# A change to a kernel

A Trainium2 kernel in raw Bass. Each change is traced through the code before it is run; then its result is given, and at the end why.

## The inputs

From the reference program:

~~~python
kernel_name = 'mk_adj_preln_d4_adj_r2_1ae990'
~~~

The reference program's inputs, by name, type and shape:

~~~text
x: float32 [1354, 256]
adj: int32 [1354, 1354]
L0_gnn_W: float32 [256, 256]
L1_gnn_W1: float32 [8, 256, 64]
L1_gnn_a1: float32 [8, 128]
L1_gnn_Wo: float32 [512, 256]
L1_gnn_ao: float32 [512]
L1_gnn_lin1_w: float32 [256, 512]
L1_gnn_lin1_b: float32 [512]
L1_gnn_lin2_w: float32 [512, 256]
L1_gnn_lin2_b: float32 [256]
L2_gnn_in_W: float32 [256, 256]
L2_gnn_in_b: float32 [256]
L2_gnn_out_W: float32 [256, 256]
L2_gnn_out_b: float32 [256]
L2_gnn_r_W: float32 [256, 768]
L2_gnn_r_b: float32 [256]
L2_gnn_z_W: float32 [256, 768]
L2_gnn_z_b: float32 [256]
L2_gnn_h_W: float32 [256, 768]
L2_gnn_h_b: float32 [256]
L2_gnn_o1_W: float32 [256, 256]
L2_gnn_o1_b: float32 [256]
L2_gnn_o2_W: float32 [256, 256]
L2_gnn_o2_b: float32 [256]
L3_gnn_W: float32 [256, 256]
L3_gnn_a: float32 [64]
L3_gnn_gamma: float32 [256]
L3_gnn_beta: float32 [256]
~~~

## The kernel

This version passes the check below. Parts that the changes do not touch are left out, as marked.

~~~python
import concourse.bass as bass
from concourse import mybir
from contextlib import ExitStack
F32 = mybir.dt.float32
F32R = mybir.dt.float32r
F16 = mybir.dt.float16
I32 = mybir.dt.int32
ALU = mybir.AluOpType
ACT = mybir.ActivationFunctionType
AX = mybir.AxisListType
RMAX = bass.bass_isa.ReduceOp.max
N, D = 1354, 256
NT = (N + 127) // 128
NP = NT * 128
TAIL = N - (NT - 1) * 128
CH = [(0, 512), (512, 512), (1024, NP - 1024)]
CHV = [(0, 512), (512, 512), (1024, N - 1024)]
class Scope:
    def __init__(self, nc, ctx, tag):
        self.nc, self.ctx, self.tag, self.sems = nc, ctx, tag, []
    def sb(self, name, shape, dt):
        return self.ctx.enter_context(self.nc.sbuf_tensor(f"{self.tag}_{name}", shape, dt))
    def ps(self, name, shape, dt):
        return self.ctx.enter_context(self.nc.psum_tensor(f"{self.tag}_{name}", shape, dt))
    def sem(self, name):
        self.sems.append(self.nc.alloc_semaphore(f"{self.tag}_{name}"))
        return self.sems[-1]
    def block(self):
        self.ctx.callback(self.clear)
        return self.ctx.enter_context(self.nc.Block())
    def clear(self):
        self.nc.clear_and_free_semaphores(self.sems)
        self.nc.all_engine_barrier()
class Chain:
    def __init__(self, eng, sem):
        self.eng, self.sem, self.n = eng, sem, 0
    def done(self, ins):
        self.n += 1
        ins.then_inc(self.sem, 1)
    def wait(self):
        self.eng.wait_ge(self.sem, self.n)
    def step(self, ins):
        self.done(ins)
        self.wait()
def load_graph(nc, g, x_dram, adj_dram):
    with ExitStack() as ctx:
        s = Scope(nc, ctx, "load")
        NS = 3
        stage = s.sb("stage", [128, NS, N], I32)
        tp8 = [s.ps(f"tp8_{i}", [128, 8, 128], F16) for i in range(2)]
        tp3 = [s.ps(f"tp3_{i}", [128, NT - 8, 128], F16) for i in range(2)]
        arrived = [s.sem(f"arrived{i}") for i in range(NS)]
        x_in, cleared, ident_ok, even_ok, odd_ok, pad_ok = (
            s.sem(k) for k in ("x_in", "cleared", "ident_ok", "even_ok", "odd_ok", "pad_ok"))
        few = s.sb("few", [128, 3], F32)
        deg = [s.ps(f"deg{i}", [128, 512], F32) for i in range(3)]
        one16 = s.sb("one16", [128, 128], F16)
        turned, out8, out3, deg_mm, v = (s.sem(k) for k in ("turned", "out8", "out3", "deg_mm", "v"))
        block = s.block()
        def rows(t):
            return 128 if t < NT - 1 else TAIL
        @block.sync
        def _(sp):
            for t in range(NT):
                if t >= NS:
                    u = t - NS
                    sp.wait_ge(even_ok if u % 2 == 0 else odd_ok, u // 2 + 1)
                sp.dma_start(stage[0:rows(t), t % NS, :],
                             adj_dram[t * 128:t * 128 + rows(t), :]).then_inc(arrived[t % NS], 16)
        @block.gpsimd
        def _(pool):
            fills = [(g.A[:, :, N:NP], 0.0), (g.A[64:128, NT - 1, 0:N], 0.0), (g.x[64:128, NT - 1, :], 0.0),
                     (g.ident[:, :], 0.0), (g.ident16[:, :], 0.0), (g.ones[:, :], 1.0), (one16[:, :], 1.0)]
            for n, (region, value) in enumerate(fills):
                pool.memset(region, value).then_inc(cleared, 1)
                pool.wait_ge(cleared, n + 1)
            for m in (g.ident, g.ident16):
                pool.affine_select(out=m[:, :], in_=m[:, :], compare_op=ALU.not_equal, fill=1.0, base=0,
                                   pattern=[[-1, 128]], channel_multiplier=1).then_inc(ident_ok, 1)
            pool.wait_ge(ident_ok, 2)
            pool.tensor_copy(g.A[:, NT - 1, N:NP], g.ident16[:, TAIL:128]).then_inc(pad_ok, 1)
# ... lines 82 to 87 left out
        def _(act):
# ... lines 89 to 91 left out
            act.dma_start(g.x[0:TAIL, NT - 1, :], x_dram[(NT - 1) * 128:N, :]).then_inc(x_in, 16)
            for r in range(NT):
                if r % 2 == 1:
                    convert(act, lambda o, i: act.activation(o, i, ACT.Copy), r, odd_ok)
                if r >= 1:
                    act.wait_ge(turned, r)
                    act.activation(g.AT[:, 8:NT, (r - 1) * 128:r * 128], tp3[(r - 1) % 2][:, :, :],
                                   ACT.Copy).then_inc(out3, 1)
            act.wait_ge(turned, NT)
            act.activation(g.AT[:, 8:NT, (NT - 1) * 128:NP], tp3[(NT - 1) % 2][:, :, :],
                           ACT.Copy).then_inc(out3, 1)
            act.wait_ge(x_in, 32)
        @block.vector
        def _(dve):
            for r in range(NT):
                if r % 2 == 0:
                    convert(dve, dve.tensor_copy, r, even_ok)
                if r >= 1:
                    dve.wait_ge(turned, r)
                    dve.tensor_copy(g.AT[:, 0:8, (r - 1) * 128:r * 128], tp8[(r - 1) % 2][:, :, :]).then_inc(out8, 1)
            dve.wait_ge(turned, NT)
            dve.tensor_copy(g.AT[:, 0:8, (NT - 1) * 128:NP], tp8[(NT - 1) % 2][:, :, :]).then_inc(out8, 1)
            c_ = Chain(dve, v)
            for c, (a, w) in enumerate(CHV):
                dve.wait_ge(deg_mm, c + 1)
                c_.done(dve.tensor_reduce(few[:, c:c + 1], deg[c][:, 0:w], axis=AX.X, op=ALU.min))
            c_.wait()
            c_.step(dve.tensor_reduce(g.fewest[:, :], few[:, :], axis=AX.X, op=ALU.min))
        @block.tensor
        def _(pe):
            pe.wait_ge(ident_ok, 2)
            pe.wait_ge(cleared, 7)
            pe.wait_ge(pad_ok, 1)
            for r in range(NT):
                pe.wait_ge(even_ok if r % 2 == 0 else odd_ok, r // 2 + 1)
                if r >= 2:
                    pe.wait_ge(out8, r - 1)
                    pe.wait_ge(out3, r - 1)
                for c in range(NT):
                    out = tp8[r % 2][:, c, :] if c < 8 else tp3[r % 2][:, c - 8, :]
                    mm = pe.transpose(out, g.A[:, r, c * 128:(c + 1) * 128], g.ident16[:, :])
                mm.then_inc(turned, 1)
            pe.wait_ge(out8, NT)
            pe.wait_ge(out3, NT)
            for c, (a, w) in enumerate(CHV):
                for t in range(NT):
                    mm = pe.matmul(deg[c][:, 0:w], one16[:, :], g.AT[:, t, a:a + w], start=t == 0, stop=t == NT - 1)
                mm.then_inc(deg_mm, 1)
def layernorm_relu(nc, g, tag):
    with ExitStack() as ctx:
        s = Scope(nc, ctx, tag)
        stats = s.sb("stats", [128, NT, 6], F32)
        mv = s.sb("mv", [128, NT, 2], F32)
        eps = s.sb("eps", [128, 1], F32)
        std, rstd, shift = (s.sb(k, [128, NT], F32) for k in ("std", "rstd", "shift"))
        h = s.sb("h", [128, NT, D], F32)
        tp = [s.ps(f"tp{i}", [128, 2, 256], F32) for i in range(3)]
        v, std_ok, scale_ok, h_ok, turned, out = (
            s.sem(k) for k in ("v", "std_ok", "scale_ok", "h_ok", "turned", "out"))
        pairs = [(a, min(2, NT - a)) for a in range(0, NT, 2)]
        block = s.block()
        @block.vector
        def _(dve):
            c = Chain(dve, v)
            c.done(dve.memset(eps[:, :], 1e-5))
            for t in range(NT):
                c.done(dve.bn_stats(stats[:, t, :], g.x[:, t, :]))
            c.wait()
            for t in range(NT):
                c.done(dve.bn_aggr(mv[:, t, :], stats[:, t, :]))
            c.wait()
            dve.wait_ge(std_ok, 1)
            c.step(dve.reciprocal(rstd[:, :], std[:, :]))
            dve.scalar_tensor_tensor(out=shift[:, :], in0=mv[:, :, 0], scalar=-1.0, in1=rstd[:, :],
                                     op0=ALU.mult, op1=ALU.mult).then_inc(scale_ok, 1)
            for n, (a, k) in enumerate(pairs):
                dve.wait_ge(turned, n + 1)
                dve.tensor_copy(g.hT[:, :, a * 128:(a + k) * 128], tp[n % 3][:, :, 0:k * 128]).then_inc(out, 1)
        @block.scalar
        def _(act):
            act.wait_ge(v, 1 + 2 * NT)
            act.activation(std[:, :], mv[:, :, 1], ACT.Sqrt, bias=eps[:, 0:1]).then_inc(std_ok, 1)
            act.wait_ge(scale_ok, 1)
            for t in range(NT):
                act.activation(h[:, t, :], g.x[:, t, :], ACT.Relu, bias=shift[:, t:t + 1],
                               scale=rstd[:, t:t + 1]).then_inc(h_ok, 1)
        @block.tensor
        def _(pe):
            for n, (a, k) in enumerate(pairs):
                if n >= 3:
                    pe.wait_ge(out, n - 2)
                pe.wait_ge(h_ok, a + k)
                for q in range(k):
                    for f in range(2):
                        mm = pe.transpose(tp[n % 3][:, f, q * 128:(q + 1) * 128],
# ... lines 187 to 196 stand in the diff
        norm_row = s.sb("norm_row", [128, NP], F32)
        diag = s.sb("diag", [128, NT, 128], F16)
        den = s.sb("den", [128, 2, NP], F32)
        sim = s.sb("sim", [128, 2, NP], F32)
        sqT = sim
# ... lines 202 to 219 stand in the diff
                    pe.wait_ge(whT_out, n - 2)
                for k in range(2):
                    mm = pe.matmul(bank[n % 3][:, 0:w], wT[:, k, m * 128:(m + 1) * 128], g.hT[:, k, a:a + w],
                                   start=k == 0, stop=k == 1)
                mm.then_inc(whT_mm, 1)
            for t in range(NT):
                if t >= 3:
                    pe.wait_ge(wh_out, t - 2)
                    pe.wait_ge(nsq_ok, t - 2)
                for k in range(2):
                    mm = pe.matmul(bank[3 + t % 3][:, 0:D], g.hT[:, k, t * 128:(t + 1) * 128], wT[:, k, :],
                                   start=k == 0, stop=k == 1)
                mm.then_inc(wh_mm, 1)
            pe.wait_ge(whT_out, 6)
            pe.wait_ge(sq_ok, 2)
            for c, (a, w) in enumerate(CH):
                for k in range(2):
                    mm = pe.matmul(bank[c][:, 0:w], g.ones[:, :], sqT[:, k, a:a + w], start=k == 0, stop=k == 1)
                mm.then_inc(nb_mm, 1)
            pe.wait_ge(norm_ok, 4)
            pe.wait_ge(wh_out, NT)
            pe.wait_ge(nsq_ok, NT)
            for t in range(NT):
                for c, (a, w) in enumerate(CH):
                    n = 3 * t + c
                    if n >= 6:
                        pe.wait_ge(dot_used, n - 5)
                    for k in range(2):
                        mm = pe.matmul(bank[n % 6][:, 0:w], whT[:, k, t * 128:(t + 1) * 128], whT[:, k, a:a + w],
                                       start=k == 0, stop=k == 1)
                    mm.then_inc(dot_mm, 1)
            pe.wait_ge(dot_used, 3 * NT)
            for r in range(NT):
                if r >= 8:
                    pe.wait_ge(agg_out, r - 7)
                for t in range(NT):
                    pe.wait_ge(probs_ok, t + 1)
                    mm = pe.matmul(bank[r % 8][:, 0:D + 1], probs[:, t, r * 128:(r + 1) * 128], wh[:, t, :],
                                   start=t == 0, stop=t == NT - 1)
                mm.then_inc(agg_mm, 1)
        @block.scalar
        def _(act):
            for n, (m, c) in enumerate(blocks):
                a, w = CH[c]
                act.wait_ge(whT_mm, n + 1)
                act.activation(whT[:, m, a:a + w], bank[n % 3][:, 0:w], ACT.Copy).then_inc(whT_out, 1)
            for t in range(NT):
                act.wait_ge(wh_out, t + 1)
                act.activation(probs[:, t, 0:D], bank[3 + t % 3][:, 0:D], ACT.Square,
                               accum_out=nsq[:, t:t + 1]).then_inc(nsq_ok, 1)
            act.wait_ge(nsq_ok, NT)
            act.activation(norm[:, :], nsq[:, :], ACT.Sqrt).then_inc(norm_ok, 1)
            for c, (a, w) in enumerate(CH):
                act.wait_ge(nb_mm, c + 1)
                act.activation(norm_row[:, a:a + w], bank[c][:, 0:w], ACT.Sqrt).then_inc(norm_ok, 1)
            for t in range(NT):
                act.wait_ge(dot_used, 3 * t + 3)
                act.activation(sim[:, t % 2, :], sim[:, t % 2, :], ACT.Exp).then_inc(exp_ok, 1)
        @block.gpsimd
        def _(pool):
            for m in range(2):
                pool.wait_ge(whT_out, 3 * m + 3)
                pool.tensor_tensor(sqT[:, m, :], whT[:, m, :], whT[:, m, :], ALU.mult).then_inc(sq_ok, 1)
        @block.vector
        def _(dve):
            c_ = Chain(dve, v)
            c_.done(dve.memset(wh[:, :, D:D + 1], 1.0))
            for t in range(NT):
                dve.wait_ge(wh_mm, t + 1)
                dve.tensor_copy(wh[:, t, 0:D], bank[3 + t % 3][:, 0:D]).then_inc(wh_out, 1)
            for t in range(NT):
                c_.done(dve.tensor_tensor(diag[:, t, :], g.AT[:, t, t * 128:(t + 1) * 128], g.ident16[:, :], ALU.max))
            dve.wait_ge(norm_ok, 4)
            def mask(t):
                dve.wait_ge(exp_ok, t + 1)
                c_.wait()
                dve.tensor_tensor(probs[:, t, :], sim[:, t % 2, :], g.AT[:, t, :], ALU.mult).then_inc(v, 1)
                c_.n += 1
                c_.wait()
                dve.tensor_tensor(probs[:, t, t * 128:(t + 1) * 128], sim[:, t % 2, t * 128:(t + 1) * 128],
                                  diag[:, t, :], ALU.mult).then_inc(probs_ok, 1)
            for t in range(NT):
                if t >= 2:
                    dve.wait_ge(dot_used, 3 * (t - 1))
                c_.step(dve.tensor_scalar(den[:, t % 2, :], norm_row[:, :], norm[:, t:t + 1], 1e-8, ALU.mult, ALU.add))
                c_.step(dve.reciprocal(den[:, t % 2, :], den[:, t % 2, :]))
                if t >= 2:
                    dve.wait_ge(probs_ok, t - 1)
                for c, (a, w) in enumerate(CH):
                    n = 3 * t + c
                    dve.wait_ge(dot_mm, n + 1)
                    ins = dve.tensor_tensor(sim[:, t % 2, a:a + w], bank[n % 6][:, 0:w], den[:, t % 2, a:a + w],
                                            ALU.mult)
                    ins.then_inc(dot_used, 1)
                if t >= 1:
                    mask(t - 1)
            mask(NT - 1)
            for r in range(NT):
                dve.wait_ge(agg_mm, r + 1)
                c_.step(dve.reciprocal(rsum[:, r:r + 1], bank[r % 8][:, D:D + 1]))
                dve.scalar_tensor_tensor(out=g.x[:, r, :], in0=bank[r % 8][:, 0:D], scalar=rsum[:, r:r + 1],
                                         in1=g.x[:, r, :], op0=ALU.mult, op1=ALU.add).then_inc(agg_out, 1)
def gat(nc, g, tag, inT, KT, w_dram, ai_dram, aj_dram, H, O, val):
    with ExitStack() as ctx:
        s = Scope(nc, ctx, tag)
# ... lines 325 to 330 left out
        b.row = [s.sb(f"row{p}", [H, NP], F32R) for p in range(2)]
        b.val = val
        gat_prelude(nc, g, tag + "p", inT, KT, w_dram, ai_dram, aj_dram, H, O, b)
        near = nc.values_load(g.near[0:1, 0:1], min_val=0, max_val=1)
        with nc.If(near == 1):
# ... lines 336 to 339 left out
        with nc.Else():
# ... lines 341 to 343 left out
def gat_prelude(nc, g, tag, inT, KT, w_dram, ai_dram, aj_dram, H, O, b):
    HO, V1 = H * O, O + 1
    val, wa = b.val, b.wa
    with ExitStack() as ctx:
        s = Scope(nc, ctx, tag)
# ... lines 349 to 363 left out
        rowf = s.sb("rowf", [H, NP], F32)
        sb_ = [s.ps(f"sb{i}", [128, 512], F32) for i in range(3)]
        ag = [s.ps(f"ag{i}", [128, 512], F32) for i in range(5)]
        v, w_in, a_in, wa_ok, sd_mm, top_ok, topb_mm, dn_mm, dn_ok, f_ok, wh_mm, val_ok, dcol_ok, relu_ok, exp_ok, hi_ok = (
            s.sem(k) for k in ("v", "w_in", "a_in", "wa_ok", "sd_mm", "top_ok", "topb_mm", "dn_mm", "dn_ok", "f_ok",
                               "wh_mm", "val_ok", "dcol_ok", "relu_ok", "exp_ok", "hi_ok"))
        peak_ok, max_ok, max_mm = (s.sem(k) for k in ("peak_ok", "max_ok", "max_mm"))
        block = s.block()
        @block.sync
        def _(sp):
            sp.dma_start(w[:, :, :], w_dram.rearrange("(k p) o -> p k o", p=128)).then_inc(w_in, 16)
            for n, a in enumerate((ai_dram, aj_dram)):
                k = a.shape[0]
                for r in range(HO // k):
                    sp.dma_start(ab[:, n, r * k:(r + 1) * k], a.partition_broadcast(128)).then_inc(a_in, 16)
        n_in = 16 * (HO // ai_dram.shape[0] + HO // aj_dram.shape[0])
        @block.tensor
        def _(pe):
            pe.wait_ge(w_in, 16)
            def wh(t):
# ... lines 384 to 387 left out
                for k in range(KT):
                    mm = pe.matmul(ag[2 + t % 3][:, 0:HO], inT[:, k, t * 128:(t + 1) * 128], w[:, k, :],
                                   start=k == 0, stop=k == KT - 1)
                mm.then_inc(wh_mm, 1)
            for t in range(3):
                wh(t)
            pe.wait_ge(wa_ok, 2 * KT)
            for c, (a, wd) in enumerate(CH):
# ... lines 396 to 405 left out
            pe.matmul(ag[1][:, 0:4 * H], g.ones[0:2 * H, :], dtop[:, :, :], start=True, stop=True).then_inc(topb_mm, 1)
            for t in range(3, NT):
                wh(t)
            if H > 1:
                pe.wait_ge(max_ok, 1)
                pe.transpose(ag[0][0:1, 0:128], absmax[:, 0:1], g.ident[:, :]).then_inc(max_mm, 1)
        @block.scalar
        def _(act):
            act.wait_ge(dn_ok, 2 if H > 1 else 1)
            act.activation(b.f[:, :, 0, :], dn[:, :, :], ACT.Exp, scale=0.2).then_inc(f_ok, 1)
            act.activation(b.hj[:, :, :], dn[:, :, :], ACT.Exp, scale=0.8).then_inc(f_ok, 1)
            if H > 1:
                act.activation(b.f[:, :, 1, :], dn[:, :, :], ACT.Exp).then_inc(f_ok, 1)
                act.activation(b.ri[:, :, :], sn[:, :, :], ACT.Exp, scale=-0.8).then_inc(f_ok, 1)
            act.wait_ge(dcol_ok, 1)
            for c, (a, wd) in enumerate(CH):
                ps = sb_[c][0:H, 0:wd]
                act.activation(ps, ps, ACT.Relu, bias=dcol[:, 0:1]).then_inc(relu_ok, 1)
                act.wait_ge(relu_ok, c + 1)
                act.activation(rowf[:, a:a + wd], ps, ACT.Exp, scale=-0.8).then_inc(exp_ok, 1)
            act.wait_ge(exp_ok, 3)
            act.activation(b.row[0][:, :], rowf[:, :], ACT.Copy).then_inc(hi_ok, 1)
            if H > 1:
                for t in range(NT):
                    act.wait_ge(wh_mm, t + 1)
                    act.activation(val[:, t, :].rearrange("p (h o) -> p h o", o=V1)[:, :, 0:O],
                                   ag[2 + t % 3][:, 0:HO].rearrange("p (h o) -> p h o", o=O),
                                   ACT.Copy).then_inc(val_ok, 1)
        @block.vector
        def _(dve):
            c_ = Chain(dve, v)
            dve.wait_ge(w_in, 16)
            dve.wait_ge(a_in, n_in)
            for n in range(2):
                for k in range(KT):
# ... lines 441 to 444 left out
                    dve.tensor_reduce(wa[:, k, n * H:(n + 1) * H], prod[:, q, :].rearrange("p (h o) -> p h o", h=H),
                                      axis=AX.X, op=ALU.add).then_inc(wa_ok, 1)
            for c, (a, wd) in enumerate(CHV):
                dve.wait_ge(sd_mm, c + 1)
                ps = sb_[c][0:2 * H, 0:wd]
# ... lines 450 to 456 left out
            dve.tensor_scalar(dtop[:, 1, :], g.ident[0:2 * H, 0:2 * H], top[:, 1:2], None,
                              ALU.mult).then_inc(top_ok, 1)
# ... lines 459 to 466 left out
            dve.tensor_tensor(dn[:, :, :], b.sd[:, :, H:2 * H], tb, ALU.subtract).then_inc(dn_ok, 1)
            c_.step(dve.tensor_tensor(dt[:, :], topb[0:H, H:2 * H], g.ident[0:H, 0:H], ALU.mult))
            dve.tensor_reduce(dcol[:, :], dt[:, :], axis=AX.X, op=ALU.add).then_inc(dcol_ok, 1)
            if H == 1:
                dve.wait_ge(f_ok, 2)
                for t in range(NT):
                    dve.wait_ge(wh_mm, t + 1)
                    c_.done(dve.tensor_copy(val[:, t, O:V1], b.f[:, t, 0, :]))
                    dve.tensor_tensor(val[:, t, 0:O], ag[2 + t % 3][:, 0:O], b.f[:, t, 0, :].broadcast_to([128, O]),
                                      ALU.mult).then_inc(val_ok, 1)
            else:
# ... lines 478 to 487 left out
                dve.scalar_tensor_tensor(out=absmax[:, 0:1], in0=absmax[:, 1:2], scalar=-1.0, in1=absmax[:, 0:1],
                                         op0=ALU.mult, op1=ALU.max).then_inc(max_ok, 1)
# ... lines 490 to 502 left out
            dve.wait_ge(hi_ok, 1)
            c_.step(dve.tensor_tensor(b.row[1][:, :], rowf[:, :], b.row[0][:, :].bitcast(F32), ALU.subtract))
def hold(eng, sem, value, passed):
    eng.wait_ge(sem, value)
    eng.sem_inc(passed, 1)
# ... lines 508 to 513 left out
def gat_heads(nc, g, tag, H, O, b):
# ... lines 515 to 518 left out
    NG, NB = len(groups), 4
    in_chunk = [[n for n, (a, k) in enumerate(groups) if c[0] <= a * 128 < c[0] + c[1]] for c in CH]
    val, hj = b.val, b.hj
    with ExitStack() as ctx:
# ... lines 523 to 529 left out
        both = s.sb("both", [128, NT, 2, V1], F32)
        sb_ = [s.ps(f"sb{i}", [128, 512], F32) for i in range(3)]
        ag = [s.ps(f"ag{i}", [128, 512], F32) for i in range(NB)]
        sel_ok, vf_ok, vhi_ok, vlo_ok, vneg_ok, s_mm, row_ok, neg_ok, agg_mm, agg_out, sum_ok, val_ok, passed = (
            s.sem(k) for k in ("sel_ok", "vf_ok", "vhi_ok", "vlo_ok", "vneg_ok", "s_mm", "row_ok", "neg_ok", "agg_mm",
                               "agg_out", "sum_ok", "val_ok", "passed"))
        block = s.block()
        @block.sync
        def _(sp):
            sp.sem_inc(passed, 1)
        @block.tensor
        def _(pe):
# ... lines 542 to 550 left out
            def head(h, e, follow):
                pe.wait_ge(vneg_ok, h + 1)
                for c in range(3):
                    if follow:
                        rows(h + 1, 1 - e, c)
                    for n in in_chunk[c]:
                        a, k = groups[n]
                        last = n - NB if n >= NB else max(m for m in range(NG) if m % NB == n % NB) - NG
                        pe.wait_ge(agg_out, NG * h + last + 1 + NG)
                        for i in range(k):
                            off = (a + i) * 128 - CH[c][0]
# ... lines 562 to 569 left out
                        mm.then_inc(agg_mm, 1)
            head_pairs(pe, H, head)
        @block.gpsimd
        def _(pool):
            pool.sem_inc(agg_out, NG)
            pool.sem_inc(val_ok, 2)
# ... lines 576 to 578 left out
            def values(h, e):
                pool.tensor_tensor(vf[:, :, :, :],
                                   val[:, :, bass.ds(h * V1, V1)].unsqueeze(2).broadcast_to([128, NT, 2, V1]),
                                   b.f[:, :, :, bass.ds(h, 1)].broadcast_to([128, NT, 2, V1]),
                                   ALU.mult).then_inc(vf_ok, 1)
                pool.wait_ge(vhi_ok, h + 1)
                pool.tensor_tensor(vv[e][:, :, 1:6:4, :], vf[:, :, :, :], vv[e][:, :, 0:5:4, :],
                                   ALU.subtract).then_inc(vlo_ok, 1)
            def total(h, e):
                pool.wait_ge(val_ok, h + 2)
                pool.wait_ge(agg_out, NG * h + NG + NG)
                pool.tensor_tensor(both[:, :, :, :], parts[e][:, :, 0:4:2, :], parts[e][:, :, 1:4:2, :],
                                   ALU.add).then_inc(sum_ok, 1)
                hold(pool, sum_ok, 2 * h + 1, passed)
                pool.tensor_tensor(both[:, :, 0, :], both[:, :, 0, :],
                                   b.ri[:, :, bass.ds(h, 1)].broadcast_to([128, NT, V1]), ALU.mult).then_inc(sum_ok, 1)
                hold(pool, sum_ok, 2 * h + 2, passed)
                pool.tensor_tensor(val[:, :, bass.ds(h * V1, V1)], both[:, :, 0, :], both[:, :, 1, :],
                                   ALU.add).then_inc(val_ok, 1)
# ... lines 598 to 613 left out
        def _(act):
            def rows(h, c):
# ... lines 616 to 619 left out
                act.activation(row[:, c, 0:wd], sb_[c][:, 0:wd], ACT.Copy).then_inc(row_ok, 1)
            def high(h, e):
                act.wait_ge(vf_ok, h + 1)
                act.activation(vv[e][:, :, 0:5:4, :], vf[:, :, :, :], ACT.Copy).then_inc(vhi_ok, 1)
            def negate(h, e):
                act.wait_ge(vlo_ok, h + 1)
                act.activation(vv[e][:, :, 2:4, :], vv[e][:, :, 4:6, :], ACT.Copy, scale=-1.0).then_inc(vneg_ok, 1)
# ... lines 627 to 630 left out
            def head(h, e, follow):
                act.wait_ge(val_ok, h + 1)
                for c in range(3):
                    if follow:
                        rows(h + 1, c)
                    for n in in_chunk[c]:
                        a, k = groups[n]
                        act.wait_ge(agg_mm, NG * h + n + 1)
                        act.activation(parts[e][:, a:a + k, :, :],
                                       ag[n % NB][:, 0:k * 4 * V1].rearrange("p (i q o) -> p i q o", q=4, o=V1),
                                       ACT.Copy).then_inc(agg_out, 1)
# ... lines 642 to 647 left out
        def _(dve):
            def head(h, e, follow):
                for c in range(3):
                    a, wd = CH[c]
                    dve.wait_ge(row_ok, 3 * h + c + 1)
                    dve.wait_ge(agg_out, NG * h + in_chunk[c][-1] + 1)
                    for t in range(NT):
                        dve.scalar_tensor_tensor(out=neg[c][:, t, :], in0=row[:, c, 0:wd],
                                                 scalar=hj[:, t, bass.ds(h, 1)], in1=g.AT[:, t, a:a + wd],
                                                 op0=ALU.is_ge, op1=ALU.mult).then_inc(neg_ok, 1)
            head_pairs(dve, H, head)
def gat_one_head(nc, g, tag, O, b):
    V1 = O + 1
    NB = 4
    with ExitStack() as ctx:
# ... lines 663 to 665 left out
        pt = [s.sb(f"pt{c}", [128, NT, CH[c][1]], F32) for c in range(3)]
        sb_ = [s.ps(f"sb{i}", [128, 512], F32) for i in range(3)]
        ag = [s.ps(f"ag{i}", [128, 512], F32) for i in range(NB)]
        sel_ok, s_mm, row_ok, pt_ok, agg_mm, agg_out, sp_passed = (
            s.sem(k) for k in ("sel_ok", "s_mm", "row_ok", "pt_ok", "agg_mm", "agg_out", "sp_passed"))
        block = s.block()
        @block.sync
        def _(sp):
            sp.sem_inc(sp_passed, 1)
        @block.gpsimd
        def _(pool):
            pool.tensor_copy(sel[:, :], g.ones[0:1, :]).then_inc(sel_ok, 1)
# ... lines 678 to 694 left out
        def _(act):
            for c, (a, wd) in enumerate(CH):
                act.wait_ge(s_mm, c + 1)
                act.activation(row[:, c, 0:wd], sb_[c][:, 0:wd], ACT.Copy).then_inc(row_ok, 1)
            for r in range(NT):
                act.wait_ge(agg_mm, r + 1)
                act.activation(g.sums1[:, r, :], ag[r % NB][:, 0:V1], ACT.Copy).then_inc(agg_out, 1)
        @block.vector
        def _(dve):
            for c, (a, wd) in enumerate(CH):
                dve.wait_ge(row_ok, c + 1)
                for t in range(NT):
                    dve.scalar_tensor_tensor(out=pt[c][:, t, :], in0=row[:, c, 0:wd], scalar=b.hj[:, t, 0:1],
                                             in1=g.AT[:, t, a:a + wd], op0=ALU.max, op1=ALU.mult).then_inc(pt_ok, 1)
NEG = -9e15
def gat_rowwise(nc, g, tag, inT, KT, w_dram, H, O, b):
    V1, HO = O + 1, H * O
    val = b.val
    with ExitStack() as ctx:
# ... lines 714 to 722 left out
        neg, total, inv = (s.sb(k, [128, 1], F32) for k in ("neg", "total", "inv"))
        bank = [s.ps(f"bank{i}", [128, 512], F32) for i in range(8)]
        w_in, wh_mm, val_ok, copied, d_mm, d_ok, v, sc_ok, p_ok, pn_ok, t_mm, t_ok, a_mm, a_ok, passed = (
            s.sem(k) for k in ("w_in", "wh_mm", "val_ok", "copied", "d_mm", "d_ok", "v", "sc_ok", "p_ok", "pn_ok",
                               "t_mm", "t_ok", "a_mm", "a_ok", "passed"))
        block = s.block()
        @block.sync
        def _(sp):
            sp.dma_start(w[:, :, :], w_dram.rearrange("(k p) o -> p k o", p=128)).then_inc(w_in, 16)
        @block.gpsimd
        def _(pool):
            pool.memset(p[:, N:NP], 0.0).then_inc(copied, 1)
            pool.wait_ge(copied, 1)
            pool.wait_ge(val_ok, NT)
            pool.sem_inc(a_ok, 1)
            with pool.Fori(0, H) as h:
                pool.wait_ge(a_ok, NT * h + 1)
                pool.sem_inc(passed, 1)
                pool.tensor_copy(wab[:, :, :], b.wa[:, :, bass.ds(h + H, 1)].broadcast_to([128, KT, 128])).then_inc(copied, 1)
                pool.tensor_copy(vh[:, :, :], val[:, :, bass.ds(h * V1, V1)]).then_inc(copied, 1)
# ... lines 743 to 770 left out
        def _(act):
            with act.Fori(0, H) as h:
                for r in range(NT):
                    act.wait_ge(sc_ok, NT * h + r + 1)
                    act.activation(p[:, 0:N], e[:, 0:N], ACT.Exp, bias=neg[:, 0:1],
                                   accum_out=total[:, 0:1]).then_inc(p_ok, 1)
                    act.wait_ge(a_mm, NT * h + r + 1)
                    act.sem_inc(passed, 1)
                    dst = val[:, r, bass.ds(h * V1, V1)] if H > 1 else g.sums1[:, r, :]
                    act.activation(dst, bank[0][:, 0:V1], ACT.Copy).then_inc(a_ok, 1)
# ... lines 781 to 819 left out
def normalise_elu(nc, g, tag, raw, H, O, outT):
    HO, V1 = H * O, O + 1
    F = HO // 128
    with ExitStack() as ctx:
        s = Scope(nc, ctx, tag)
        inv = s.sb("inv", [128, NT, H], F32)
        xn, e, y = (s.sb(k, [128, 2, HO], F32) for k in ("xn", "e", "y"))
        tp = [s.ps(f"tp{i}", [128, F, 128], F32) for i in range(3)]
        v, neg_ok, exp_ok, y_ok, turned, out = (s.sem(k) for k in ("v", "neg_ok", "exp_ok", "y_ok", "turned", "out"))
        block = s.block()
        @block.vector
        def _(dve):
# ... lines 832 to 834 left out
            def finish(t):
                b = t % 2
                dve.wait_ge(exp_ok, t + 1)
                c.step(dve.tensor_scalar(e[:, b, :], e[:, b, :], -1.0, None, ALU.add))
                if t >= 2:
                    dve.wait_ge(turned, t - 1)
                dve.scalar_tensor_tensor(out=y[:, b, :], in0=xn[:, b, :], scalar=0.0, in1=e[:, b, :],
                                         op0=ALU.max, op1=ALU.add).then_inc(y_ok, 1)
# ... lines 843 to 853 left out
        def _(act):
            for t in range(NT + 1):
                if t < NT:
                    act.wait_ge(neg_ok, t + 1)
                    act.activation(e[:, t % 2, :], e[:, t % 2, :], ACT.Exp).then_inc(exp_ok, 1)
                if t >= 1:
                    act.wait_ge(turned, t)
                    act.activation(outT[:, :, (t - 1) * 128:t * 128], tp[(t - 1) % 3][:, :, :],
                                   ACT.Copy).then_inc(out, 1)
        @block.tensor
        def _(pe):
            for t in range(NT):
                pe.wait_ge(y_ok, t + 1)
                if t >= 3:
                    pe.wait_ge(out, t - 2)
                for f in range(F):
                    mm = pe.transpose(tp[t % 3][:, f, :], y[:, t % 2, f * 128:(f + 1) * 128], g.ident[:, :])
                mm.then_inc(turned, 1)
def mlp(nc, g, tag, inT, w1T_dram, b1_dram, func, w2T_dram, b2_dram, check_symmetry=False):
    M = w1T_dram.shape[1]
    F = M // 128
    with ExitStack() as ctx:
# ... lines 876 to 881 left out
        bank = [s.ps(f"bank{i}", [128, 512], F32) for i in range(8)]
        w_in, z_mm, z_ok, y_mm, y_ok = (s.sem(k) for k in ("w_in", "z_mm", "z_ok", "y_mm", "y_ok"))
        block = s.block()
# ... lines 885 to 890 left out
            def _(pool):
                pool.wait_ge(most_ok, 1)
                pool.partition_all_reduce(most[:, 1:2], most[:, 0:1], 128, RMAX).then_inc(all_ok, 1)
        @block.sync
        def _(sp):
            sp.dma_start(w1[:, :, :], w1T_dram.rearrange("(k p) o -> p k o", p=128)).then_inc(w_in, 16)
            sp.dma_start(b1[:, :], b1_dram).then_inc(w_in, 16)
            sp.dma_start(w2[:, :, :], w2T_dram.rearrange("(k p) o -> p k o", p=128)).then_inc(w_in, 16)
            sp.dma_start(b2[:, :], b2_dram.unsqueeze(0)).then_inc(w_in, 16)
# ... lines 900 to 919 left out
        def _(act):
            act.wait_ge(w_in, 64)
            for n, (c, m) in enumerate(blocks):
                a, w = CH[c]
                act.wait_ge(z_mm, n + 1)
                act.activation(z[:, m, a:a + w], bank[n % 4][:, 0:w], func, bias=b1[:, m:m + 1]).then_inc(z_ok, 1)
        @block.vector
        def _(dve):
            if check_symmetry:
                c = Chain(dve, v)
                c.step(dve.tensor_tensor(diff[:, :, :], g.A[:, :, 0:N], g.AT[:, :, 0:N], ALU.subtract))
                dve.tensor_reduce(most[:, 0:1], diff[:, :, :], axis=AX.XY, op=ALU.max).then_inc(most_ok, 1)
                dve.wait_ge(all_ok, 1)
                c.step(dve.tensor_scalar(g.symmetric[:, :], most[0:1, 1:2], 0.0, None, ALU.is_le))
            for t in range(NT):
                dve.wait_ge(y_mm, t + 1)
                dve.tensor_tensor(g.x[:, t, :], bank[4 + t % 4][:, 0:D], g.x[:, t, :], ALU.add).then_inc(y_ok, 1)
# ... lines 937 to 952 left out
def gate_weights(nc, g, d, tag, sides, gw, bw, deg, nm):
    with ExitStack() as ctx:
# ... lines 955 to 968 left out
        bank = [s.ps(f"bank{i}", [128, 512], F32) for i in range(8)]
        w_in, v, lhs_ok, g_mm, hi_ok, lo_ok, b_mm, b_ok, d_mm, d_ok, turned, nhi, nlo = (
            s.sem(k) for k in ("w_in", "v", "lhs_ok", "g_mm", "hi_ok", "lo_ok", "b_mm", "b_ok", "d_mm", "d_ok",
                               "turned", "nhi", "nlo"))
        block = s.block()
        HALF = 3 * D // 2
# ... lines 975 to 978 left out
        def _(sp):
            for i, name in enumerate(("in_W", "out_W")):
                sp.dma_start(win[:, i, :, :], d[name].rearrange("(k p) o -> p k o", p=128)).then_inc(w_in, 16)
            for i, name in enumerate(("r_WT", "z_WT", "h_WT")):
                sp.dma_start(wst[:, :, i * D:(i + 1) * D],
                             d[name].rearrange("(k p) o -> p k o", p=128)).then_inc(w_in, 16)
            for i, name in enumerate(("in_b", "out_b")):
                sp.dma_start(bcol[:, i, :], d[name]).then_inc(w_in, 16)
            for i, name in enumerate(("r_b", "z_b", "h_b")):
                sp.dma_start(brow[:, i * D:(i + 1) * D], d[name].unsqueeze(0)).then_inc(w_in, 16)
# ... lines 989 to 1042 left out
        def _(act):
            for n, (side, k, half) in enumerate(prods):
                act.wait_ge(g_mm, n + 1)
                act.activation(gw[0][:, 2 * side + k, half * HALF:(half + 1) * HALF], bank[n % 4][:, 0:HALF],
                               ACT.Copy).then_inc(hi_ok, 1)
            for k in range(2):
                act.activation(gw[0][:, own + k, :], wst[:, 4 + k, :], ACT.Copy).then_inc(hi_ok, 1)
            for t in range(NT):
                act.wait_ge(turned, t + 1)
                act.activation(nm[0][:, t, :], bank[t % 4][:, 0:D], ACT.Copy, scale=STATE_SCALE).then_inc(nhi, 1)
        @block.vector
        def _(dve):
# ... lines 1055 to 1066 left out
            for half in range(2):
                cols = slice(half * HALF, (half + 1) * HALF)
                ps = bank[4 + half][0:6, 0:HALF]
# ... lines 1070 to 1082 left out
def gated_steps(nc, g, tag, sides, gw, bw, deg, nm):
# ... lines 1084 to 1087 left out
    with ExitStack() as ctx:
# ... lines 1089 to 1096 left out
        sp_passed = s.sem("sp_passed")
        st_hi, st_lo, rz_mm, h_mm, gate_out = (s.sem(k) for k in ("st_hi", "st_lo", "rz_mm", "h_mm", "gate_out"))
        rs_ok, rs_hi, rs_lo, upd, new_ok, turned = (s.sem(k) for k in ("rs_ok", "rs_hi", "rs_lo", "upd", "new_ok", "turned"))
        block = s.block()
# ... lines 1101 to 1105 left out
        def _(pool):
            pool.sem_inc(sums_lo, 2)
            pool.sem_inc(gate_out, 6)
            pool.sem_inc(h_mm, 2)
        @block.tensor
        def _(pe):
            def add_up(step, c):
                a, w = CHV[c]
                for m in range(M):
                    n = number[("sum", c, m)]
                    adj = g.AT if m < 2 else g.A
                    f = m % 2
                    pe.wait_ge(sums_lo, U * step + n + 1)
                    for t in range(NT):
                        if n == 0 and t == NT - 1:
                            pe.wait_ge(sums_lo, U * step + 2)
                        for p in range(2):
                            mm = pe.matmul(sums[n % 2][:, 0:w], nm[p][:, t, f * 128:(f + 1) * 128],
                                           adj[:, t, a:a + w], start=t + p == 0, stop=t == NT - 1 and p == 1)
                    mm.then_inc(sums_mm, 1)
# ... lines 1126 to 1176 left out
        def _(sp):
            sp.sem_inc(sp_passed, 1)
# ... lines 1179 to 1294 left out
def batchnorm_out(nc, g, raw, H, O, gamma_dram, beta_dram, out_dram):
    V1 = O + 1
    with ExitStack() as ctx:
        s = Scope(nc, ctx, "bn")
        inv = s.sb("inv", [128, NT, H], F32)
# ... lines 1300 to 1304 left out
        bank = [s.ps(f"bank{i}", [128, 512], F32) for i in range(2)]
        v, w_in, hp_ok, sum_mm, sq_ok, var_ok, std_ok, cen_ok, pre_ok, relu_ok, x_ok, stored = (
            s.sem(k) for k in ("v", "w_in", "hp_ok", "sum_mm", "sq_ok", "var_ok", "std_ok", "cen_ok", "pre_ok",
                               "relu_ok", "x_ok", "stored"))
        block = s.block()
        @block.sync
        def _(sp):
            sp.dma_start(gb[:, 0, :], gamma_dram.partition_broadcast(128)).then_inc(w_in, 16)
            sp.dma_start(gb[:, 1, :], beta_dram.partition_broadcast(128)).then_inc(w_in, 16)
            for t in range(NT):
                k = 128 if t < NT - 1 else TAIL
                sp.wait_ge(x_ok, t + 1)
                sp.dma_start(out_dram[t * 128:t * 128 + k, :], g.x[0:k, t, :]).then_inc(stored, 16)
            sp.wait_ge(stored, 16 * NT)
        @block.tensor
        def _(pe):
            for b, (src, ok) in enumerate(((hp, hp_ok), (sq, sq_ok))):
                for t in range(NT):
                    k = 128 if t < NT - 1 else TAIL
                    pe.wait_ge(ok, t + 1)
                    mm = pe.matmul(bank[b][:, 0:D], g.ones[0:k, :], src[0:k, t, :], start=t == 0, stop=t == NT - 1)
                mm.then_inc(sum_mm, 1)
        @block.scalar
        def _(act):
            for t in range(NT):
                act.wait_ge(cen_ok, t + 1)
                act.activation(sq[:, t, :], hp[:, t, :], ACT.Square).then_inc(sq_ok, 1)
            act.wait_ge(var_ok, 1)
            act.activation(tmp[:, :], tmp[:, :], ACT.Sqrt, bias=eps[:, 0:1]).then_inc(std_ok, 1)
# ... lines 1334 to 1365 left out
        g.AT = s.sb("AT", [128, NT, NP], F16)
        g.x = s.sb("x", [128, NT, D], F32)
        g.hT = s.sb("hT", [128, 2, NP], F32)
        g.ident = s.sb("ident", [128, 128], F32)
        g.ident16 = s.sb("ident16", [128, 128], F16)
        g.ones = s.sb("ones", [128, 128], F32)
        g.fewest = s.sb("fewest", [128, 1], F32)
        g.near = s.sb("near", [1, 1], I32)
# ... lines 1374 to 1427 left out
~~~

## The check

Each version is built for the chip and then run in the instruction-level simulator with its race detector on. The run must end, and the outputs must be finite and agree with the reference within bounds. A version can fail by a data race, a semaphore race, a deadlock, NaN or inf, wrong values, a read of memory that it has not written, or a refusal by the build. The simulator fills memory that was never written with NaN and refuses most reads of bytes that still belong to an earlier tile.

## Change 1, to the kernel above

~~~diff
--- before.py
+++ after.py
@@ -187,10 +187,188 @@
                                           h[:, a + q, f * 128:(f + 1) * 128], g.ident[:, :])
                 mm.then_inc(turned, 1)
 def cosine_attention(nc, g, wT_dram):
+    with ExitStack() as outer:
+        so = Scope(nc, outer, "cos")
+        wT = so.sb("wT", [128, 2, D], F32)
+        wh = so.sb("wh", [128, NT, D + 1], F32)
+        nsq = so.sb("nsq", [128, NT], F32)
+        with ExitStack() as ctx:
+            s = Scope(nc, ctx, "cosp")
+            squares = s.sb("squares", [128, 2, D], F32)
+            least = s.sb("least", [128, 1], F32)
+            least1 = s.sb("least1", [1, 1], F32)
+            bank = [s.ps(f"bank{i}", [128, 512], F32) for i in range(4)]
+            w_in, wh_mm, wh_out, nsq_ok, least_ok, least_mm, v = (
+                s.sem(k) for k in ("w_in", "wh_mm", "wh_out", "nsq_ok", "least_ok", "least_mm", "v"))
+            block = s.block()
+            @block.sync
+            def _(sp):
+                sp.dma_start(wT[:, :, :], wT_dram.rearrange("(k p) o -> p k o", p=128)).then_inc(w_in, 16)
+            @block.gpsimd
+            def _(pool):
+                pool.memset(wh[:, :, D:D + 1], 1.0).then_inc(v, 1)
+            @block.tensor
+            def _(pe):
+                pe.wait_ge(w_in, 16)
+                for t in range(NT):
+                    if t >= 3:
+                        pe.wait_ge(wh_out, t - 2)
+                        pe.wait_ge(nsq_ok, t - 2)
+                    for k in range(2):
+                        mm = pe.matmul(bank[t % 3][:, 0:D], g.hT[:, k, t * 128:(t + 1) * 128], wT[:, k, :],
+                                       start=k == 0, stop=k == 1)
+                    mm.then_inc(wh_mm, 1)
+                pe.wait_ge(least_ok, 1)
+                pe.transpose(bank[3][0:1, 0:128], least[:, :], g.ident[:, :])
+                pe.transpose(bank[3][0:1, 128:256], nsq[:, NT - 1:NT], g.ident[:, :]).then_inc(least_mm, 1)
+            @block.scalar
+            def _(act):
+                for t in range(NT):
+                    act.wait_ge(wh_mm, t + 1)
+                    if t >= 2:
+                        act.wait_ge(nsq_ok, t - 1)
+                    act.activation(squares[:, t % 2, :], bank[t % 3][:, 0:D], ACT.Square,
+                                   accum_out=nsq[:, t:t + 1]).then_inc(nsq_ok, 1)
+            @block.vector
+            def _(dve):
+                for t in range(NT):
+                    dve.wait_ge(wh_mm, t + 1)
+                    dve.tensor_copy(wh[:, t, 0:D], bank[t % 3][:, 0:D]).then_inc(wh_out, 1)
+                dve.wait_ge(nsq_ok, NT)
+                dve.tensor_reduce(least[:, :], nsq[:, 0:NT - 1], axis=AX.X, op=ALU.min).then_inc(least_ok, 1)
+                dve.wait_ge(least_mm, 1)
+                dve.tensor_reduce(least1[:, :], bank[3][0:1, 0:128 + TAIL], axis=AX.X, op=ALU.min).then_inc(least_ok, 1)
+                dve.wait_ge(least_ok, 2)
+                dve.tensor_scalar(g.near[:, :], least1[:, :], 1.0, None, ALU.is_ge).then_inc(least_ok, 1)
+        long = nc.values_load(g.near[0:1, 0:1], min_val=0, max_val=1)
+        with nc.If(long == 1):
+            cosine_long(nc, g, wh, nsq)
+        with nc.Else():
+            cosine_short(nc, g, wT, wh)
+def cosine_long(nc, g, wh, nsq):
     with ExitStack() as ctx:
-        s = Scope(nc, ctx, "cos")
-        wT = s.sb("wT", [128, 2, D], F32)
-        wh = s.sb("wh", [128, NT, D + 1], F32)
+        s = Scope(nc, ctx, "cosl")
+        norm, inv = (s.sb(k, [128, NT], F32) for k in ("norm", "inv"))
+        unit = s.sb("unit", [128, 3, D], F32)
+        uT = [s.sb(f"uT{p}", [128, 2, NP], F32R) for p in range(2)]
+        diag = s.sb("diag", [128, NT, 128], F16)
+        pt = [s.sb(f"pt{c}", [128, NT, CH[c][1]], F32) for c in range(3)]
+        rsum = s.sb("rsum", [128, NT], F32)
+        cosb = [s.ps(f"cosb{i}", [128, 512], F32) for i in range(4)]
+        ag = [s.ps(f"ag{i}", [128, 512], F32) for i in range(4)]
+        norm_ok, inv_ok, unit_ok, turned, hi_ok, lo_ok, cos_mm, exp_ok, mask_ok, pt_ok, agg_mm, rsum_ok, agg_out, diag_ok = (
+            s.sem(k) for k in ("norm_ok", "inv_ok", "unit_ok", "turned", "hi_ok", "lo_ok", "cos_mm", "exp_ok",
+                               "mask_ok", "pt_ok", "agg_mm", "rsum_ok", "agg_out", "diag_ok"))
+        block = s.block()
+        @block.sync
+        def _(sp):
+            sp.sem_inc(norm_ok, 1)
+        @block.gpsimd
+        def _(pool):
+            pool.sem_inc(norm_ok, 1)
+        @block.tensor
+        def _(pe):
+            for t in range(NT):
+                pe.wait_ge(unit_ok, t + 1)
+                if t >= 4:
+                    pe.wait_ge(lo_ok, t - 3)
+                for f in range(2):
+                    mm = pe.transpose(cosb[t % 4][:, f * 128:(f + 1) * 128], unit[:, t % 3, f * 128:(f + 1) * 128],
+                                      g.ident[:, :])
+                mm.then_inc(turned, 1)
+            pe.wait_ge(lo_ok, NT)
+            def cosines(c):
+                a, w = CH[c]
+                for t in range(NT):
+                    n = NT * c + t
+                    if n >= 4:
+                        pe.wait_ge(exp_ok, n - 3)
+                    for q, (p, r) in enumerate(((0, 0), (0, 1), (1, 0))):
+                        for k in range(2):
+                            mm = pe.matmul(cosb[n % 4][:, 0:w], uT[p][:, k, t * 128:(t + 1) * 128],
+                                           uT[r][:, k, a:a + w], start=q == 0 and k == 0, stop=q == 2 and k == 1)
+                    mm.then_inc(cos_mm, 1)
+            def add_up(c):
+                for r in range(CH[c][0] // 128, (CH[c][0] + CH[c][1]) // 128):
+                    if r >= 4:
+                        pe.wait_ge(agg_out, r - 3)
+                    off = r * 128 - CH[c][0]
+                    for t in range(NT):
+                        pe.wait_ge(pt_ok, NT * c + t + 1)
+                        mm = pe.matmul(ag[r % 4][:, 0:D + 1], pt[c][:, t, off:off + 128], wh[:, t, :],
+                                       start=t == 0, stop=t == NT - 1)
+                    mm.then_inc(agg_mm, 1)
+            cosines(0)
+            cosines(1)
+            add_up(0)
+            cosines(2)
+            add_up(1)
+            add_up(2)
+        @block.scalar
+        def _(act):
+            act.activation(norm[:, :], nsq[:, :], ACT.Sqrt).then_inc(norm_ok, 1)
+            for t in range(NT):
+                act.wait_ge(turned, t + 1)
+                act.activation(uT[0][:, :, t * 128:(t + 1) * 128],
+                               cosb[t % 4][:, 0:D].rearrange("p (f i) -> p f i", i=128), ACT.Copy).then_inc(hi_ok, 1)
+            for c in range(3):
+                w = CH[c][1]
+                for t in range(NT):
+                    n = NT * c + t
+                    act.wait_ge(cos_mm, n + 1)
+                    act.activation(pt[c][:, t, :], cosb[n % 4][:, 0:w], ACT.Exp).then_inc(exp_ok, 1)
+        @block.vector
+        def _(dve):
+            for t in range(NT):
+                dve.tensor_tensor(diag[:, t, :], g.AT[:, t, t * 128:(t + 1) * 128], g.ident16[:, :],
+                                  ALU.max).then_inc(diag_ok, 1)
+            dve.wait_ge(norm_ok, 3)
+            dve.tensor_scalar(inv[:, :], norm[:, :], 1e-20, None, ALU.max).then_inc(inv_ok, 1)
+            dve.wait_ge(inv_ok, 1)
+            dve.reciprocal(inv[:, :], inv[:, :]).then_inc(inv_ok, 1)
+            dve.wait_ge(inv_ok, 2)
+            def low(t):
+                dve.wait_ge(hi_ok, t + 1)
+                dve.tensor_tensor(uT[1][:, :, t * 128:(t + 1) * 128],
+                                  cosb[t % 4][:, 0:D].rearrange("p (f i) -> p f i", i=128),
+                                  uT[0][:, :, t * 128:(t + 1) * 128].bitcast(F32), ALU.subtract).then_inc(lo_ok, 1)
+            for t in range(NT):
+                if t >= 3:
+                    dve.wait_ge(turned, t - 2)
+                dve.tensor_scalar(unit[:, t % 3, :], wh[:, t, 0:D], inv[:, t:t + 1], None, ALU.mult).then_inc(unit_ok, 1)
+                if t >= 2:
+                    low(t - 2)
+            low(NT - 2)
+            low(NT - 1)
+            dve.wait_ge(diag_ok, NT)
+            def finish(r):
+                dve.wait_ge(agg_mm, r + 1)
+                dve.reciprocal(rsum[:, r:r + 1], ag[r % 4][:, D:D + 1]).then_inc(rsum_ok, 1)
+                dve.wait_ge(rsum_ok, r + 1)
+                dve.scalar_tensor_tensor(out=g.x[:, r, :], in0=ag[r % 4][:, 0:D], scalar=rsum[:, r:r + 1],
+                                         in1=g.x[:, r, :], op0=ALU.mult, op1=ALU.add).then_inc(agg_out, 1)
+            for c, (a, w) in enumerate(CH):
+                for t in range(NT):
+                    dve.wait_ge(exp_ok, NT * c + t + 1)
+                    block_ = pt[c][:, t, :]
+                    d = t * 128 - a
+                    if 0 <= d < w:
+                        pieces = [(0, d, None), (d, d + 128, diag[:, t, :]), (d + 128, w, None)]
+                    else:
+                        pieces = [(0, w, None)]
+                    pieces = [p for p in pieces if p[0] < p[1]]
+                    for n, (lo, hi, m) in enumerate(pieces):
+                        mask = g.AT[:, t, a + lo:a + hi] if m is None else m
+                        ins = dve.tensor_tensor(block_[:, lo:hi], block_[:, lo:hi], mask, ALU.mult)
+                        ins.then_inc(pt_ok if n == len(pieces) - 1 else mask_ok, 1)
+                if c == 2:
+                    for r in range(0, 4):
+                        finish(r)
+            for r in range(4, NT):
+                finish(r)
+def cosine_short(nc, g, wT, wh):
+    with ExitStack() as ctx:
+        s = Scope(nc, ctx, "coss")
         whT = s.sb("whT", [128, 2, NP], F32)
         nsq = s.sb("nsq", [128, NT], F32)
         norm = s.sb("norm", [128, NT], F32)
@@ -202,18 +380,17 @@
         probs = s.sb("probs", [128, NT, NP], F32)
         rsum = s.sb("rsum", [128, NT], F32)
         bank = [s.ps(f"bank{i}", [128, 512], F32) for i in range(8)]
-        w_in, wh_mm, wh_out, whT_mm, whT_out, sq_ok, nb_mm, norm_ok, nsq_ok = (
-            s.sem(k) for k in ("w_in", "wh_mm", "wh_out", "whT_mm", "whT_out", "sq_ok", "nb_mm", "norm_ok", "nsq_ok"))
+        sp_passed, wh_mm, wh_out, whT_mm, whT_out, sq_ok, nb_mm, norm_ok, nsq_ok = (
+            s.sem(k) for k in ("sp_passed", "wh_mm", "wh_out", "whT_mm", "whT_out", "sq_ok", "nb_mm", "norm_ok", "nsq_ok"))
         dot_mm, dot_used, exp_ok, probs_ok, agg_mm, agg_out, v = (
             s.sem(k) for k in ("dot_mm", "dot_used", "exp_ok", "probs_ok", "agg_mm", "agg_out", "v"))
         block = s.block()
         blocks = [(m, c) for m in range(2) for c in range(3)]
         @block.sync
         def _(sp):
-            sp.dma_start(wT[:, :, :], wT_dram.rearrange("(k p) o -> p k o", p=128)).then_inc(w_in, 16)
+            sp.sem_inc(sp_passed, 1)
         @block.tensor
         def _(pe):
-            pe.wait_ge(w_in, 16)
             for n, (m, c) in enumerate(blocks):
                 a, w = CH[c]
                 if n >= 3:
~~~

### Trace

1. The diff in order.
 - Hunk 1 makes `cosine_attention` a prelude. It loads `wT`, computes `wh` and `nsq` through `bank[0..2]`, reduces the least squared norm through `bank[3]` into `g.near`, and branches.
 - The same hunk adds `cosine_long`: `norm`, `inv`, `unit` (3 slots), `uT` (two F32R halves), `diag`, `pt`, PSUM `cosb` (4) and `ag` (4), 14 semaphores.
 - `cosine_short` keeps the old body with its own `nsq`, and takes `wT` and `wh` as arguments.
 - Hunk 2 renames `w_in` to `sp_passed`, replaces the DMA by a `sem_inc`, and drops `pe.wait_ge(w_in, 16)`.

2. Prelude, TensorE. `pe.wait_ge(w_in, 16)` covers the one DMA.
 - t=0,1,2 write `bank[0]`, `bank[1]`, `bank[2]` and raise `wh_mm` to 1, 2, 3.
 - t=3 writes `bank[0]` after `wh_out`>=1 and `nsq_ok`>=1, so both readers of tile 0 are done.
 - t=10 writes `bank[1]` after both reach 8, that is tile 7, the previous user of `bank[1]`.
 Reuse by TensorE is closed by those two waits.

3. Prelude, the two readers of a bank. ScalarE: `act.wait_ge(wh_mm, t + 1)`, then `act.activation(squares[:, t % 2, :], bank[t % 3][:, 0:D], ACT.Square, ...)`. VectorE: `dve.wait_ge(wh_mm, t + 1)`, then `dve.tensor_copy(wh[:, t, 0:D], bank[t % 3][:, 0:D])`. Is there an order between them?
 - t=0: `wh_mm`=1 releases both engines. ScalarE has no other wait for t<2; VectorE has none at all. Both read `bank[0]`, 128 partitions, columns 0 to 255.
 - t=5: ScalarE also waits `nsq_ok`>=4, which is its own counter. VectorE waits `wh_mm`>=6 only. Both read `bank[2]`.
 - t=10: ScalarE waits `nsq_ok`>=9, again its own. Both read `bank[1]`.
 ScalarE never waits on `wh_out`, and VectorE waits on `nsq_ok` only after its loop. The TensorE waits order later writes against the readers, not the readers against each other.

4. Does read against read matter? The Trainium skill's PSUM page says that any two different engines on one bank and 32-partition quadrant at once raise `PSUM_COLLISION`, ScalarE read with VectorE read included, and that colliding readers mostly get wrong data. Both reads here cover all four quadrants. The old body, kept in `cosine_short`, has `act.wait_ge(wh_out, t + 1)` before its Square, which puts the ScalarE read after the VectorE copy; the prelude does not carry that wait over. At t=0 both engines are idle and released by the same increment, so the overlap is the natural schedule. This is an unordered PSUM bank conflict.

5. Rest of the prelude. `squares` slot t%2 is rewritten after `nsq_ok`>=t-1, which covers tile t-2. `least` is read by the transpose after `least_ok`>=1, and that increment follows `nsq_ok`>=11, so column 10 of `nsq` is also complete. The two transposes fill row 0, columns 0 to 255 of `bank[3]`; the reduction reads 0 to 201 (128 + TAIL, TAIL=74), all written. `least_ok`>=2 precedes the read of `least1`. The ones column of `wh` comes from GpSimd into SBUF, disjoint from columns 0 to 255. Its `v` has no waiter in this block; its users are in later blocks.

6. `cosine_long`, transposes. t=4 reuses `cosb[0]` after `lo_ok`>=1. ScalarE reads on `turned`; `low(t)` waits `hi_ok`>=t+1, so the two readers of this bank are ordered, unlike step 3. Can it lock? Unit 4 needs `turned`>=2, which needs units 0 and 1 only; transpose 4 needs `low(0)`, issued after unit 2. Unit 10 needs `turned`>=8, whose transpose 7 needs `lo_ok`>=4, and `low(3)` is issued after unit 5. It advances.

7. `cosine_long`, cosines. The first writes of `cosb` follow `lo_ok`>=11. n=4 waits `exp_ok`>=1; n=32 waits 29. ScalarE is the only reader. For c=0, t=2 the pieces are (0,256), (256,384), (384,512), and only the last raises `pt_ok`; they are three disjoint VectorE writes in queue order. In the last chunk, a=1024 and w=384, t=10 gives d=256 and pieces (0,256) and (256,384). Bounds hold.

8. `ag`. `add_up(0)` uses r=0..3 with no earlier user. `cosines(2)` is issued before `add_up(1)`, and VectorE needs `exp_ok` up to 33 before `finish(0)`; `cosines(2)` depends only on ScalarE. r=4 then waits `agg_out`>=1, r=10 waits 7. No cycle. `ag` is read only by VectorE, after `agg_mm`.

9. Space and operands. Per partition, the `cosl` tensors are 88 + 3072 + 22528 + 2816 + 61952 + 44, about 90.5 KB. The old body needs more, with `probs` at 61952 plus `whT`, `norm_row`, `den` and `sim` at 39424. PSUM is 8 banks, and the prelude's four are in a closed scope. Each matmul output has at most 512 fp32 columns. GpSimd touches only SBUF. `norm_ok` reaches 3 from three single increments and is waited on only at 3, so the wait is met by exactly that set.

10. `cosine_short`. The removed `w_in` wait goes with the removed DMA; `wT` was waited for in the prelude's block. Its `wh` and `nsq` are written again there, with the ScalarE read still after `wh_out`.

11. Weighing. Only step 3 leaves a fault, and it stands ahead of the branch, so every run meets it: ScalarE and VectorE read `bank[0]`, then `bank[1]`, with nothing between them. No deadlock, space or uninitialised read was found that comes earlier. The remaining doubt is whether the detector counts two reads of a PSUM bank as a conflict. The forecast is a data race of the bank-conflict kind in the prelude.

Verdict before the run: it fails with a data race (chance of passing: 17 in 100).

### Result

The version failed with a data race.

~~~text
PsumBankConflict: PSUM bank conflict (core 0): Activation READ(cosp_bank0) and the earlier DVE READ(cosp_bank0) both use PSUM bank 0, partitions 0-31, and nothing orders them: the earlier instruction is DVE instruction #53 and engine Activation is only synchronized with DVE instructions through #52.
Prior Instruction I-605 : DVE TensorCopy wait:S[cosp_wh_mm]>=1 out=[dt.float32@cos_wh_set:[[2827, 128], [1, 256]]] in=[dt.float32@cosp_bank0_set:[[512, 128], [1, 256]]]  update:S[cosp_wh_out]++1
Current Instruction I-572 : ACT Activation wait:S[cosp_wh_mm]>=1 out=[dt.float32@cosp_squares_set:[[512, 128], [1, 256]], dt.float32@cos_nsq_set:[[11, 128], [1, 1]]] in=[dt.float32@cosp_bank0_set:[[512, 128], [1, 256]], 0, 1, 0] func=ActivationFunctionType.Square  update:S[cosp_nsq_ok]++1
~~~

## Trying a fix

Steps 3 and 4 found this: I-605 is the t=0 copy out of `cosp_bank0` (DVE #53), I-572 the Square reading that bank. Both wait only for `cosp_wh_mm`>=1, so Activation knows DVE through #52. The Square needs the missing `wh_out` wait.

~~~diff
--- before.py
+++ after.py
@@ -228,4 +228,5 @@
                     if t >= 2:
                         act.wait_ge(nsq_ok, t - 1)
+                    act.wait_ge(wh_out, t + 1)
                     act.activation(squares[:, t % 2, :], bank[t % 3][:, 0:D], ACT.Square,
                                    accum_out=nsq[:, t:t + 1]).then_inc(nsq_ok, 1)
~~~

`wh_out`>=t+1 is raised by the copy of the same tile, so each Square follows its bank's VectorE read at every t. VectorE waits for `nsq_ok` only after its loop, and TensorE needs both counts only for tile t-3, so no cycle arises. No tensor, semaphore or increment is added. The remaining risk is a second fault in `cosine_long` or in the branch, which this early stop could have hidden; the printed waits there appear closed. Chance of passing: 87 in 100.

The patched version passed the check.

The run confirms that one wait removes the reported conflict and that nothing behind it fails the check; the patched version was not run on a chip. It cures the fault, giving up only the overlap of one tile's copy and Square. `act.wait_ge(wh_mm, t + 1)` is now implied by the new wait and could go. In place of the new wait, a `nsq_ok`>=t+1 wait before VectorE's copy would order the pair the other way; both waits together would deadlock.

## Why change 1 failed

The deciding rule stands on the Trainium skill's PSUM page: two engines on one bank and quadrant must be ordered, reads against reads included. Before the change, `act.wait_ge(wh_out, t + 1)` put the Square behind the copy, and `cosine_short` still has it. A chip would be harmed when the reads overlap: that page reports `PSUM_COLLISION` and mostly wrong data for colliding readers. Not run on a chip.

The trace in hindsight. The forecast was right. Steps 3 and 4 decided it. The result settles the doubt left in step 11: the detector does count two reads of one bank. The patched version passed, so the check found no second fault on the branches that the run took; a branch not taken is not tested by it.

To carry over. When a change gives two engines a read of the same PSUM bank and 32-partition quadrant, check for a wait, or a chain of waits, that orders the two readers, since waits that protect the bank's next write do not order them.
